# A change to a kernel

A Trainium2 kernel in raw Bass. Each change is traced through the code before it is run; then its result is given, and at the end why.

## The inputs

From the reference program:

~~~python
kernel_name = 'mk_gnn_resnorm_d4_gnn_r64_21f854'
~~~

The reference program's inputs, by name, type and shape:

~~~text
x: float32 [100000, 64]
src: int32 [50000]
dst: int32 [50000]
edge_attr_16: float32 [50000, 16]
edge_type_32: int32 [50000]
edge_weight: float32 [50000]
edge_weight_n2: float32 [50000]
L0_gnn_Wq: float32 [4, 16, 16]
L0_gnn_Wk: float32 [4, 16, 16]
L0_gnn_Wv: float32 [4, 16, 16]
L1_gnn_l1_wq: float32 [64, 128]
L1_gnn_l1_bq: float32 [128]
L1_gnn_l1_wk: float32 [64, 128]
L1_gnn_l1_bk: float32 [128]
L1_gnn_l1_wv: float32 [64, 128]
L1_gnn_l1_bv: float32 [128]
L1_gnn_l1_ws: float32 [64, 64]
L1_gnn_l1_bs: float32 [64]
L1_gnn_l2_wq: float32 [64, 128]
L1_gnn_l2_bq: float32 [128]
L1_gnn_l2_wk: float32 [64, 128]
L1_gnn_l2_bk: float32 [128]
L1_gnn_l2_wv: float32 [64, 128]
L1_gnn_l2_bv: float32 [128]
L1_gnn_l2_ws: float32 [64, 64]
L1_gnn_l2_bs: float32 [64]
L2_gnn_basis: float32 [30, 64, 64]
L2_gnn_coeff: float32 [32, 30]
L2_gnn_self_weight: float32 [64, 64]
L2_gnn_bias: float32 [64]
L3_gnn_W_msg: float32 [2, 144, 128]
L3_gnn_b_msg: float32 [2, 128]
L3_gnn_W_ih: float32 [2, 192, 128]
L3_gnn_W_hh: float32 [2, 192, 64]
L3_gnn_b_ih: float32 [2, 192]
L3_gnn_b_hh: float32 [2, 192]
~~~

## The kernel

This version passes the check below. Parts that the changes do not touch are left out, as marked.

~~~python
from contextlib import ExitStack
import concourse.bass as bass
from concourse import mybir
F32 = mybir.dt.float32
I32 = mybir.dt.int32
ALU = mybir.AluOpType
ACT = mybir.ActivationFunctionType
AX = mybir.AxisListType.X
P = 128
SLOTS = 4
GROUP = P * SLOTS
ROWS = 8
CHUNK = P * ROWS
CROWS = 4
CCHUNK = P * CROWS
BIG = 1e30
NOWHERE = 1 << 20
EPS = 1e-5
# ... lines 19 to 24 stand in the diff
RANK_CHUNK = 896
ZCOLS = 3584
def wait(eng, sem, value):
# ... lines 28 to 51 stand in the diff
    def __call__(self, ins):
        self.n += 1
        ins.then_inc(self.sem, 1)
        self.eng.wait_ge(self.sem, self.n)
def gnn_kernel(nc, x, src, dst, attr, etype, ew, ew2, Wq0, Wk0, Wv0, wq, bq, wk, bk, wv, bv, ws, bs,
               basis, coeff, self_w, rel_bias, Wmsg, bmsg, Wih, Whh, bih, bhh, out):
    N, D = x.shape
    E = src.shape[0]
    NA = attr.shape[1]
    H0, FH = Wq0.shape[0], Wq0.shape[1]
    H1 = wq[0].shape[1] // D
    NREL, NB = coeff.shape
    NPAIR = NREL // 2
# ... lines 65 to 67 left out
    EP = NG * GROUP
    EC = EP // P
    NCH = -(-N // CHUNK)
    NCH += NCH % 2
    NP = NCH * CHUNK
    NCC = NP // CCHUNK
    AW = D + 32
    EW = D + NA + 1
    PARTS, REST = E // EC, E % EC
    LAST_PARTS = (N - (NCH - 1) * CHUNK) // ROWS
# ... lines 78 to 84 stand in the diff
        prep_only = ExitStack()
        def sb(name, shape, dt=F32, life=ctx):
            return life.enter_context(nc.sbuf_tensor(name, shape, dt))
        def sem(name):
            return ctx.enter_context(nc.semaphore(name))
        def pair(name, shape, dt=F32, n=2):
            return [sb(f"{name}{k}", shape, dt) for k in range(n)]
        def sems(name, n=2):
            return [sem(f"{name}{k}") for k in range(n)]
# ... lines 94 to 98 left out
        aggw = dram("aggw", (NP, AW))
        meta_d, attr_d = dram("meta_d", (EP, META)), dram("attr_d", (EP, NA))
        srec_d, satt_d, key_d = dram("srec_d", (EP, META)), dram("satt_d", (EP, NA)), dram("key_d", (EP,))
        srcf_d, type_d, same_d = (dram(n, (EP,)) for n in ("srcf_d", "type_d", "same_d"))
        tgt_d = dram("tgt_d", (EP + 2,))
        logit_d, coef_d = dram("logit_d", (H1, EP)), dram("coef_d", (H1, EP))
        xst_d = dram("xst_d", (NG, D, GROUP))
        relw_d = dram("relw_d", (NREL, D * D))
# ... lines 107 to 112 stand in the diff
        qkv_w = sb("qkv_w", [D, 3 * D])
        wk_t, wq_t = pair("wk_t", [P, P]), pair("wq_t", [P, P])
        wv_t = pair("wv_t", [D, P])
# ... lines 116 to 121 stand in the diff
        rel_id = sb("rel_id", [P, NPAIR])
        gate_w = pair("gate_w", [P, GI])
# ... lines 124 to 130 stand in the diff
        flag, flag_i = sb("flag", [P, 1]), sb("flag_i", [1, 1], I32)
        sc_a, sc_b, sc_c = (sb(n, [P, H1, EC]) for n in ("sc_a", "sc_b", "sc_c"))
        end_col, in_col = sb("end_col", [P, H1]), sb("in_col", [P, H1])
        end_row, in_row = sb("end_row", [H1, P]), sb("in_row", [H1, P + 1])
        def once(name, shape, dt=F32):
            return sb(name, shape, dt, prep_only)
# ... lines 137 to 159 left out
        sameb = epair("sameb", [P, GROUP])
# ... lines 161 to 163 left out
        prod = epair("prod", [P, GROUP])
# ... lines 165 to 167 left out
        eq = epair("eq", [P, SLOTS, GROUP])
        junk = esb("junk", [P, SLOTS, GROUP])
        cnt, gap, shift = epair("cnt", [P, SLOTS]), epair("gap", [P, SLOTS]), epair("shift", [P, SLOTS])
        q_t, qk_t, msg_t = epair("q_t", [P, SLOTS, D]), epair("qk_t", [P, SLOTS, D]), epair("msg_t", [P, SLOTS, D])
# ... lines 172 to 181 stand in the diff
        ps = ctx.enter_context(nc.psum_tensor("ps", [P, 8, 512], F32))
        phase_done = sem("phase_done")
        ends_of = {}
        def phase_end(eng, name):
            n = ends_of.setdefault(name, len(ends_of) + 1)
            eng.drain().then_inc(phase_done, 1)
            eng.wait_ge(phase_done, 5 * n)
        def steady(eng):
            eng.wait_ge(const_ready, 1)
        def spread(flat, parts):
            return flat.unsqueeze(0).broadcast_to([parts, flat.shape[0]])
        def group_of(flat, i, k):
            return flat[bass.ds((UNROLL * i + k) * GROUP, GROUP)]
# ... lines 195 to 198 left out
        def slot_of(t, j):
            return t.rearrange("f (p j) -> f j p", j=SLOTS)[:, j, :]
        const_ready, in_ready, w_ready, dve_step = (sem(n) for n in ("const_ready", "in_ready", "w_ready", "dve_step"))
        raw_ready, pe_turned, act_moved, rel_stored = (
            sem(n) for n in ("raw_ready", "pe_turned", "act_moved", "rel_stored"))
        w_late = sem("w_late")
        agg0_zero, tables_zero = sem("agg0_zero"), sem("tables_zero")
        flag_sum, flag_set = sem("flag_sum"), sem("flag_set")
        sort_key, sort_in, sort_counted, sort_staged, sort_put, sort_back = (
            sem(n) for n in ("sort_key", "sort_in", "sort_counted", "sort_staged", "sort_put", "sort_back"))
        tgt_stored, tgt_in, recs_stored = sem("tgt_stored"), sem("tgt_in"), sem("recs_stored")
        end_ready, end_turned = sem("end_ready"), sem("end_turned")
        said = {}
        def consts(pool):
            g = nc.gpsimd
            n = [0]
            def const(ins):
                n[0] += 1
# ... lines 217 to 224 stand in the diff
            const(g.memset(stops[0:1, 0:1], -1.0))
            const(g.memset(stops[0:1, 1:2], -2.0))
            said["blank"] = n[0]
            const(g.affine_select(out=ident[:], in_=ident[:], compare_op=ALU.not_equal, fill=1.0, base=0,
                                  pattern=[[-1, P]], channel_multiplier=1))
            const(g.affine_select(out=later[:], in_=later[:], compare_op=ALU.is_gt, fill=0.0, base=0,
                                  pattern=[[-1, SLOTS], [1, GROUP]], channel_multiplier=-SLOTS))
            const(g.memset(head_sum[0:D, 0:1], float(D) ** -0.5))
            const(g.memset(head_sum[D:P, 1:2], float(D) ** -0.5))
            const(g.iota(trash[:], pattern=[[1, SLOTS]], base=NP, channel_multiplier=SLOTS,
                         allow_small_or_imprecise_dtypes=True))
            const(g.iota(rel_id[0:D, :], pattern=[[2, NPAIR]], base=0, channel_multiplier=0,
                         allow_small_or_imprecise_dtypes=True))
            const(g.iota(rel_id[D:P, :], pattern=[[2, NPAIR]], base=1, channel_multiplier=0,
# ... lines 239 to 246 stand in the diff
            sp.wait_ge(const_ready, said["blank"])
            for t, flat, at in ((dst_i, dst, 0), (src_i, src, 0), (type_i, etype, 0), (w1_t, ew, 0),
                                (w2_t, ew2, 0), (next_i, dst, 1)):
                sp.dma_start(t[0:PARTS, :], flat[at:at + PARTS * EC].rearrange("(p c) -> p c", c=EC)) \
# ... lines 251 to 255 left out
            sp.dma_start(att[PARTS:PARTS + 1, 0:REST, :], attr[PARTS * EC:E, :].unsqueeze(0)).then_inc(in_ready, 16)
            n = [0]
            def put(to, of):
                n[0] += 1
                with nc.allow_non_contiguous_dma(reason="small weights"):
                    sp.dma_start(to, of).then_inc(w_ready, 16)
# ... lines 262 to 328 left out
        def prep_scalar(act):
# ... lines 330 to 337 left out
            for r in range(2):
# ... lines 339 to 343 left out
                a.copy(whhT[r][:], ps[0:D, 2, 0:GI]).then_inc(act_moved, 1)
                act.wait_ge(pe_turned, 2 * r + 2)
                a.copy(gate_w[r][:], ps[:, 3, 0:GI])
                a.copy(gate_v[r][0:NA + 1, 0:GI], ps[0:NA + 1, 4, 0:GI]).then_inc(act_moved, 1)
            act.wait_ge(pe_turned, 5)
            a.copy(coeffT[:], ps[0:NB, 5, 0:NREL]).then_inc(act_moved, 1)
            for c in range(NBC):
                act.wait_ge(pe_turned, 6 + c)
                a.copy(relw_t[:, 512 * c:512 * (c + 1)], ps[0:NREL, 6 + c % 2, :]).then_inc(act_moved, 1)
        rec_i = rec[:].bitcast(I32)
# ... lines 354 to 361 stand in the diff
            st(v.tensor_copy(rec[:, :, M_DSTF], dst_i[:]))
            st(v.tensor_copy(rec[:, :, M_TYPE], type_i[:]))
            st(v.tensor_copy(rec_i[:, :, M_SRC], src_i[:]))
# ... lines 365 to 372 left out
        def unsorted(eng):
            eng.wait_ge(flag_set, 1)
# ... lines 375 to 493 left out
        def order_tensor(pe):
            pe.wait_ge(dve_step, said["ends"])
            for kind in range(4):
                mm = nc.tensor.transpose(ps[0:H1, 0, kind * P:(kind + 1) * P], ends2[:, kind, :], ident[:])
            mm.then_inc(ends_turned, 1)
            seg_scan_tensor(pe, 0, True)
        def order_sync(sp):
# ... lines 501 to 511 left out
            sp.wait_ge(dve_step, said["records"])
            sp.dma_start(flat(same_d), psame[:]).then_inc(recs_stored, 16)
            sp.dma_start(meta_d.rearrange("(p c) k -> p c k", c=EC), rec[:]).then_inc(recs_stored, 16)
# ... lines 515 to 521 stand in the diff
            uses += [(f"e1{r}", NG, dict(loaded=1, gathered=2 * SLOTS, kept=1, extra=1)),
                     (f"e2{r}", NG, dict(loaded=3 + H1, scattered=SLOTS)),
                     (f"n{1 + r}", NCH, dict(loaded=2 + r, stored=1))]
# ... lines 525 to 543 stand in the diff
        def record(k, m):
            return lambda j: meta[k][:, j, m:m + 1].bitcast(I32)
        def rows_of(k):
            return lambda j: idx[k][:, j:j + 1]
        def gather(pool, to, table, column, done):
            steady(pool)
            for j in range(SLOTS):
                nc.gpsimd.indirect_dma_start(
                    to[:, j, 0:D] if to.shape[2] != D else to[:, j, :], None, table,
                    bass.IndirectOffsetOnAxis(ap=column(j), axis=0)).then_inc(done, 16)
        def evac(out_, in_):
            return nc.scalar.copy(out_, in_)
        e0_turned, e0_copied, e0_qkv, e0_q, e0_qk, e0_al, e0_aw, e0_msg, e0_eq, e0_cnt, e0_shift, e0_idx, e0_sum, \
            e0_out = (sem(f"e0_{n}") for n in ("turned", "copied", "qkv", "q", "qk", "al", "aw", "msg", "eq", "cnt",
# ... lines 558 to 560 left out
        def e0_sync(sp):
            def load(i, k):
# ... lines 563 to 566 left out
                sp.dma_start(meta[k][:], group_rec(i, k)).then_inc(loaded[k], 16)
                sp.dma_start(rowb[k][:], spread(group_of(srcf_d, i, k), P)).then_inc(loaded[k], 16)
# ... lines 569 to 571 left out
        def e0_gpsimd(pool):
            pool.wait_ge(agg0_zero, 16 * (NP * D // (P * ZCOLS) + 1))
            def take(i, k):
                pool.wait_ge(loaded[k], landed("loaded", "e0", i, k))
                wait(pool, e0_turned, nth(0, i - 1, k))
                gather(pool, rows[k], x[:, :], record(k, M_DST), gathered[k])
            def give(i, k):
                pool.wait_ge(e0_out, nth(0, i, k))
                pool.wait_ge(e0_idx, nth(0, i, k))
                wait(pool, scattered[k - 1], landed("scattered", "e0", i if k else i - 1, (k - 1) % UNROLL))
                steady(pool)
                for j in range(SLOTS):
                    nc.gpsimd.indirect_dma_start(
                        agg0[:, :], bass.IndirectOffsetOnAxis(ap=idx[k][:, j:j + 1], axis=0),
                        outd[k][:, j, :], None, compute_op=ALU.add).then_inc(scattered[k], 16)
            pipeline(pool, NG, take, (3, give))
            wait_all(pool, "scattered", "e0")
        def e0_tensor(pe):
            t = nc.tensor
            def front(i, k):
                pe.wait_ge(gathered[k], landed("gathered", "e0", i, k))
                wait(pe, e0_copied, nth(0, i, k) - 2)
                steady(pe)
                for j in range(SLOTS):
                    mm = t.transpose(ps[0:D, k % 2, j * P:(j + 1) * P], rows[k][:, j, 0:D], ident[:])
                mm.then_inc(e0_turned, 1)
            def middle(i, k):
# ... lines 599 to 602 left out
                for j in range(SLOTS):
                    mm = t.matmul(qkv_ps[k % 2][:, j, 0:3 * D], turn[k][0:D, j * P:(j + 1) * P], qkv_w[:],
                                  start=True, stop=True)
                mm.then_inc(e0_qkv, 1)
            def back(i, k):
# ... lines 608 to 611 left out
                for j in range(SLOTS):
                    for m in range(SLOTS):
                        mm = t.matmul(ps[:, 6 + k % 2, j * D:(j + 1) * D], slot_of(eq[k][:, m, :], j),
# ... lines 615 to 617 left out
        def e0_scalar(act):
            def front(i, k):
# ... lines 620 to 626 left out
            def back(i, k):
# ... lines 628 to 670 left out
            sem(f"e1_{n}") for n in ("turned", "copied", "qk", "k", "prod", "sum", "logit"))
        def e1_sync(sp, r):
            def load(i, k):
# ... lines 674 to 684 left out
        def e1_tensor(pe, r):
            t = nc.tensor
            def front(i, k):
# ... lines 688 to 690 left out
                for j in range(SLOTS):
                    mm = t.transpose(ps[:, k % 2, j * P:(j + 1) * P], rows[k][:, j, :], ident[:])
# ... lines 693 to 698 left out
            def back(i, k):
# ... lines 700 to 703 left out
        def e1_scalar(act, r):
            def front(i, k):
# ... lines 706 to 718 left out
            def back(i, k):
# ... lines 720 to 775 left out
        def e2_sync(sp, r):
            def load(i, k):
# ... lines 778 to 789 left out
        def e2_tensor(pe, r):
            t = nc.tensor
            def front(i, k):
# ... lines 793 to 795 left out
            def back(i, k):
# ... lines 797 to 799 left out
                for j in range(SLOTS):
                    mm = t.matmul(ps[:, 2 + k % 2, j * D:(j + 1) * D], slot_of(scan[k][:], j), head_mean[:],
# ... lines 802 to 804 left out
        def run_scan(dve, i, k, rows_, of, done, r):
            dve.wait_ge(done, nth(r, i, k) - 1) if not (isinstance(i, int) and nth(r, i, k) == 1) else None
            nc.vector.tensor_tensor_scan(scan[k][0:rows_, :], sameb[k][0:rows_, :], of,
                                         scan[k - 1][0:rows_, GROUP - 1:GROUP], ALU.mult, ALU.add) \
              .then_inc(done, 1)
# ... lines 810 to 820 left out
        def e2_scalar(act, r):
            def back(i, k):
# ... lines 823 to 827 left out
        def e2_gpsimd(pool, r):
# ... lines 829 to 833 left out
            wait_all(pool, "scattered", f"e2{r}")
        e3_twice, e3_turned, e3_copied, e3_masked, e3_used, e3_msg, e3_scan, e3_sum, e3_out, e3_idx = (
            sem(f"e3_{n}") for n in ("twice", "turned", "copied", "masked", "used", "msg", "scan", "sum", "out", "idx"))
        def e3_sync(sp):
            def load(i, k):
                wait(sp, gathered[k], landed("gathered", "e3", i - 1, k))
                steady(sp)
                wait(sp, e3_scan, nth(0, i - 1, k))
                steady(sp)
                wait(sp, e3_out, nth(0, i - 1, k))
# ... lines 844 to 850 stand in the diff
                pool.wait_ge(loaded[k], landed("loaded", "e3", i, k))
                wait(pool, e3_turned, nth(0, i - 1, k))
                gather(pool, rows[k], x2[:, :], record(k, M_SRC), gathered[k])
# ... lines 854 to 857 left out
            wait_all(pool, "scattered", "e3")
        def e3_tensor(pe):
            t = nc.tensor
            def front(i, k):
# ... lines 862 to 864 left out
                for j in range(SLOTS):
                    mm = t.transpose(ps[:, k % 2, j * P:(j + 1) * P], rows[k][:, j, :], ident[:])
                mm.then_inc(e3_turned, 1)
# ... lines 868 to 883 stand in the diff
            def front(i, k):
                act.wait_ge(gathered[k], landed("gathered", "e3", i, k))
                evac(rows[k][:, :, D:P], rows[k][:, :, 0:D]).then_inc(e3_twice, 1)
                act.wait_ge(e3_turned, nth(0, i, k))
                wait(act, e3_used, NPAIR * nth(0, i - 1, k))
                evac(in_order(turn[k][:]), to_row(ps[:, k % 2, :])).then_inc(e3_copied, 1)
            pipeline(act, NG, front)
        def e3_vector(dve):
            v = nc.vector
            def mask(i, k):
                dve.wait_ge(e3_copied, nth(0, i, k))
                dve.wait_ge(loaded[k], landed("loaded", "e3", i, k))
                for m in range(NPAIR):
                    if m >= 4:
                        dve.wait_ge(e3_used, (nth(0, i, k) - 1) * NPAIR + m - 3)
                    else:
                        wait(dve, e3_used, (nth(0, i, k) - 1) * NPAIR + m - 3)
                    v.scalar_tensor_tensor(prod[m % UNROLL][:], rowb[k][:], rel_id[:, m:m + 1], turn[k][:],
                                           ALU.is_equal, ALU.mult).then_inc(e3_masked, 1)
# ... lines 903 to 909 stand in the diff
                dve.wait_ge(e3_sum, nth(0, i, k))
                dve.wait_ge(e3_idx, nth(0, i, k))
                v.tensor_tensor(outd[k][:], ps[:, 4 + k % 2, 0:SLOTS * D].rearrange("p (j d) -> p j d", j=SLOTS),
                                meta[k][:, :, M_RDEG].unsqueeze(2).broadcast_to([P, SLOTS, D]), ALU.mult) \
                 .then_inc(e3_out, 1)
            pipeline(dve, NG, (1, mask), (2, add), (3, back))
        e4_turned, e4_copied, e4_scan, e4_sum, e4_out, e4_idx = (
            sem(f"e4_{n}") for n in ("turned", "copied", "scan", "sum", "out", "idx"))
        def e4_sync(sp, r):
            def load(i, k):
# ... lines 920 to 923 left out
                wait(sp, gathered[k], landed("gathered", f"e4{r}", i - 1, k))
# ... lines 925 to 943 left out
        def e4_tensor(pe, r):
            t = nc.tensor
            def front(i, k):
# ... lines 947 to 949 left out
                for j in range(SLOTS):
                    mm = t.transpose(ps[0:AW, k % 2, j * P:(j + 1) * P], roww[k][:, j, :], ident[:])
                mm.then_inc(e4_turned, 1)
            def back(i, k):
# ... lines 954 to 956 left out
                for j in range(SLOTS):
                    mm = t.transpose(ps[:, 2 + k % 2, j * AW:(j + 1) * AW], slot_of(scan[k][0:AW, :], j),
# ... lines 959 to 961 left out
        def e4_scalar(act, r):
            def front(i, k):
                act.wait_ge(e4_turned, nth(r, i, k))
                wait(act, e4_scan, nth(r, i - 1, k))
                evac(in_order(turn[k][0:AW, :]), to_row(ps[0:AW, k % 2, :])).then_inc(e4_copied, 1)
            def back(i, k):
                act.wait_ge(e4_sum, nth(r, i, k))
                wait(act, scattered[k], landed("scattered", f"e4{r}", i - 1, k))
# ... lines 970 to 972 left out
        def e4_vector(dve, r):
            def add(i, k):
                dve.wait_ge(e4_copied, nth(r, i, k))
                dve.wait_ge(loaded[k], landed("loaded", f"e4{r}", i, k))
                wait(dve, e4_sum, nth(r, i - 1, k))
                run_scan(dve, i, k, AW, turn[k][0:AW, :], e4_scan, r)
                wait(dve, scattered[k], landed("scattered", f"e4{r}", i - 1, k))
# ... lines 980 to 989 stand in the diff
            return sum(HAS_LINEAR[:r]) * NCH + UNROLL * i + k + 1
        def nd_nrm(r, i, k):
            return sum(HAS_NORM[:r]) * NCH + UNROLL * i + k + 1
        def chunk_of(table, i, k, parts=P):
            return table[bass.ds((UNROLL * i + k) * CHUNK, parts * ROWS), :].rearrange("(p c) d -> p c d", c=ROWS)
        def node_sync(sp, r, a, g, res):
            def load(i, k):
                wait(sp, nd_y, nd(r, i - 1, k))
                last = r == 0 and isinstance(i, int) and UNROLL * i + k == NCH - 1
                parts = LAST_PARTS if last else P
                for t, of in ((node_a[k], a), (node_g[k], g), (node_r[k], res)):
                    if of is not None:
                        n = parts if of is x else P
                        sp.dma_start(t[0:n], chunk_of(of, i, k, n)).then_inc(loaded[k], 16)
            pipeline(sp, NCH, load)
        def node_tensor(pe, r):
            t = nc.tensor
            w, b = lin_w[r - 1], lin_b[r - 1]
            def front(i, k):
                pe.wait_ge(loaded[k], landed("loaded", f"n{r}", i, k))
                wait(pe, nd_copied, nd_lin(r, i, k) - 2)
                for c in range(0, ROWS, 2):
                    mm = t.transpose(ps[:, k % 2, c * D:(c + 2) * D], node_a[k][:, c:c + 2, :].rearrange("p c d -> p (c d)"),
                                     ident[:])
                mm.then_inc(nd_turned, 1)
            def back(i, k):
                pe.wait_ge(nd_copied, nd_lin(r, i, k))
                wait(pe, nd_y, nd(r, i, k) - 2)
                t.matmul(ps[:, 2 + k % 2, :], ones_row[:], b[:], start=True, stop=False, skip_group_check=True)
                for c in range(0, ROWS, 2):
                    mm = t.matmul(ps[:, 2 + k % 2, c * D:(c + 2) * D], node_t[k][:, c:c + 2, :].rearrange("p c d -> p (c d)"),
                                  w[:], start=False, stop=True, skip_group_check=True)
                mm.then_inc(nd_mm, 1)
            pipeline(pe, NCH, front, back)
        def node_scalar(act, r):
            def front(i, k):
                act.wait_ge(nd_turned, nd_lin(r, i, k))
                wait(act, nd_mm, nd_lin(r, i - 1, k))
                evac(node_t[k][:].rearrange("p c d -> p (c d)"), ps[:, k % 2, :]).then_inc(nd_copied, 1)
            def square(i, k):
# ... lines 1030 to 1036 stand in the diff
                y = node_y[k] if HAS_NORM[r] else node_o[k]
                dve.wait_ge(loaded[k], landed("loaded", f"n{r}", i, k))
                if not HAS_NORM[r]:
                    wait(dve, stored[k], landed("stored", f"n{r}", i - 1, k))
                if HAS_LINEAR[r]:
                    dve.wait_ge(nd_mm, nd_lin(r, i, k))
                mm = ps[:, 2 + k % 2, :].rearrange("p (c d) -> p c d", d=D)
                if r == 0:
                    v.tensor_tensor(y[:], node_r[k][:], node_g[k][:], ALU.add).then_inc(nd_y, 1)
                elif r == 1:
                    v.tensor_tensor(y[:], mm, node_g[k][:], ALU.add).then_inc(nd_y, 1)
                else:
                    v.tensor_tensor(node_p[k][:], mm, node_g[k][:], ALU.add).then_inc(nd_part, 1)
                    dve.wait_ge(nd_part, (r - 2) * NCH + UNROLL * i + k + 1)
                    v.tensor_tensor(y[:], node_p[k][:], node_r[k][:] if r == 2 else node_a[k][:], ALU.add) \
                     .then_inc(nd_y, 1)
                if HAS_NORM[r]:
                    center(dve, k, y, nd_y, nd(r, i, k), nd_nrm(r, i, k))
# ... lines 1055 to 1063 stand in the diff
            dve.wait_ge(y_ready, ready)
            v.tensor_reduce(node_s[k][:, 0:rows_], y[:], AX, ALU.add).then_inc(nd_s, 1)
            dve.wait_ge(nd_s, n)
            v.scalar_tensor_tensor(node_c[k][:, 0:rows_, :], node_s[k][:, 0:rows_].unsqueeze(2).broadcast_to([P, rows_, D]),
                                   -1.0 / D, y[:], ALU.mult, ALU.add).then_inc(nd_c, 1)
        def variance(dve, k, rows_, n):
            dve.wait_ge(nd_q, n)
            nc.vector.tensor_reduce(node_v[k][:, 0:rows_], node_q[k][:, 0:rows_, :], AX, ALU.add).then_inc(nd_v, 1)
# ... lines 1072 to 1078 stand in the diff
                pool.wait_ge(nd_w, done[0])
                steady(pool)
            pool.wait_ge(nd_v, n)
            steady(pool)
            step(g.tensor_scalar(var, node_v[k][:, 0:rows_], D * EPS, None, ALU.add))
            step(g.tensor_scalar(root_.bitcast(I32), var.bitcast(I32), -0.5, float(0x5f3759df), ALU.mult, ALU.add))
            for _ in range(NEWTON):
                step(g.tensor_tensor(work, root_, root_, ALU.mult))
                step(g.tensor_tensor(work, work, var, ALU.mult))
# ... lines 1088 to 1097 stand in the diff
            def store(i, k):
                if HAS_NORM[r]:
                    pool.wait_ge(nd_o, nd_nrm(r, i, k))
                else:
# ... lines 1102 to 1136 stand in the diff
                k = u % 2
                pe.wait_ge(gc_dh, gc(r, i, u))
                wait(pe, gc_copied, gc(r, i, u) - 2)
                for c in range(CROWS):
                    t.transpose(ps[:, k % 2, c * P:(c + 1) * P], cell_in[u][:, c, 0:P], ident[:])
                    mm = t.transpose(ps[0:96, 2 + k % 2, c * P:(c + 1) * P], cell_in[u][:, c, P:P + 96], ident[:])
                mm.then_inc(gc_turned, 1)
            def gates(i, u):
                k = u % 2
                pe.wait_ge(gc_copied, gc(r, i, u))
                wait(pe, gc_pre, gc(r, i, u) - 2)
                for c in range(CROWS):
                    t.matmul(gate_ps[k][:, c, :], cell_u[k][:, c * P:(c + 1) * P], gate_v[r][:],
                             start=True, stop=False, skip_group_check=True)
# ... lines 1151 to 1157 stand in the diff
                k = u % 2
                act.wait_ge(gc_turned, gc(r, i, u))
                wait(act, gc_mm, gc(r, i, u) - 2)
                evac(cell_t[k][:], ps[:, k % 2, :])
                evac(cell_u[k][:], ps[0:96, 2 + k % 2, :]).then_inc(gc_copied, 1)
            def gates(i, u):
                k = u % 2
                act.wait_ge(gc_mm, gc(r, i, u))
                wait(act, gc_zd, gc(r, i, u) - 2)
                a.activation(cell_rz[k][:], gate_ps[k][:, :, 0:2 * D], ACT.Sigmoid).then_inc(gc_rz, 1)
            def new(i, u):
                k = u % 2
                act.wait_ge(gc_pre, gc(r, i, u))
                wait(act, gc_h, gc(r, i, u) - 2)
# ... lines 1172 to 1181 stand in the diff
                dve.wait_ge(loaded[u], landed("loaded", f"c{r}", i, u))
                v.tensor_tensor(cell_in[u][:, :, 0:D], cell_in[u][:, :, H_AT:H_AT + D],
                                cell_in[u][:, :, DEG_AT:DEG_AT + 1].broadcast_to([P, CROWS, D]), ALU.mult) \
                 .then_inc(gc_dh, 1)
            def gates(i, u):
                k = u % 2
                dve.wait_ge(gc_rz, gc(r, i, u))
                v.tensor_tensor(cell_q[k][:], cell_rz[k][:, :, 0:D], gate_ps[k][:, :, GI:GI + D], ALU.mult) \
                 .then_inc(gc_rn, 1)
                dve.wait_ge(gc_rn, gc(r, i, u))
                wait(dve, gc_n, gc(r, i, u) - 2)
                v.tensor_tensor(cell_p[k][:], cell_q[k][:], gate_ps[k][:, :, 2 * D:GI], ALU.add).then_inc(gc_pre, 1)
            def finish(i, u):
                k = u % 2
                to = cell_o[u] if r == 0 else cell_h[k]
                dve.wait_ge(gc_n, gc(r, i, u))
                v.tensor_tensor(cell_d[k][:], cell_in[u][:, :, H_AT:H_AT + D], cell_n[k][:], ALU.subtract) \
                 .then_inc(gc_d, 1)
                dve.wait_ge(gc_d, gc(r, i, u))
                v.tensor_tensor(cell_z[k][:], cell_rz[k][:, :, D:2 * D], cell_d[k][:], ALU.mult).then_inc(gc_zd, 1)
                dve.wait_ge(gc_zd, gc(r, i, u))
                if r == 0:
                    wait(dve, stored[u], landed("stored", "c0", i - 1, u))
                v.tensor_tensor(to[:], cell_n[k][:], cell_z[k][:], ALU.add).then_inc(gc_h, 1)
                if r == 1:
# ... lines 1207 to 1237 stand in the diff
        @block.gpsimd
        def _(pool):
            consts(pool)
            sort_gpsimd(pool)
# ... lines 1242 to 1264 left out
        def _(dve):
# ... lines 1266 to 1293 left out
        def _(sp):
# ... lines 1295 to 1321 left out
        def _(pe):
# ... lines 1323 to 1347 left out
        def _(act):
# ... lines 1349 to 1396 left out
~~~

## The check

Each version is built for the chip and then run in the instruction-level simulator with its race detector on. The run must end, and the outputs must be finite and agree with the reference within bounds. A version can fail by a data race, a semaphore race, a deadlock, NaN or inf, wrong values, a read of memory that it has not written, or a refusal by the build. The simulator fills memory that was never written with NaN and refuses most reads of bytes that still belong to an earlier tile.

## Change 1, to the kernel above

~~~diff
--- before.py
+++ after.py
@@ -19,6 +19,7 @@
 META = 8
 M_SRC, M_DST, M_LAST, M_W, M_SRCF, M_DSTF, M_RDEG, M_TYPE = range(META)
 UNROLL = 4
+CELL_UNROLL = 8
 PEEL = 2
 NEWTON = 3
 ROOT_STEPS = 2 + 4 * NEWTON
@@ -28,24 +29,24 @@
     if isinstance(value, int) and value <= 0:
         return
     eng.wait_ge(sem, value)
-def pipeline(eng, items, *stages, tail=0):
+def pipeline(eng, items, *stages, unroll=UNROLL):
     stages = [s if isinstance(s, tuple) else (n, s) for n, s in enumerate(stages)]
-    loops = items // UNROLL - tail
+    loops = items // unroll
     def step(i, u):
         for d, stage in stages:
-            back = -((u - d) // UNROLL)
+            back = -((u - d) // unroll)
             at = i - back
-            if isinstance(at, int) and not 0 <= UNROLL * i + u - d < items:
+            if isinstance(at, int) and not 0 <= unroll * i + u - d < items:
                 continue
-            stage(at, u - d + back * UNROLL)
+            stage(at, u - d + back * unroll)
     for i in range(PEEL):
-        for u in range(UNROLL):
+        for u in range(unroll):
             step(i, u)
     with eng.Fori(PEEL, loops) as i:
-        for u in range(UNROLL):
+        for u in range(unroll):
             step(i, u)
-    for n in range(UNROLL * loops, items + max(d for d, _ in stages)):
-        step(n // UNROLL, n % UNROLL)
+    for n in range(unroll * loops, items + max(d for d, _ in stages)):
+        step(n // unroll, n % unroll)
 class Steps:
     def __init__(self, eng, sem):
         self.eng, self.sem, self.n = eng, sem, 0
@@ -78,7 +79,7 @@
     C_FULL, C_PARTS = N // CCHUNK, N % CCHUNK // CROWS
     NBC = D * D // 512
     assert (N - (NCH - 1) * CHUNK) % ROWS == 0 and 0 < LAST_PARTS <= P and N % CROWS == 0
-    assert D == 64 and H0 * FH == D and H1 * D == P and NA == 16 and NCC % 4 == 0 and REST > 1
+    assert D == 64 and H0 * FH == D and H1 * D == P and NA == 16 and NCC % CELL_UNROLL and C_FULL // CELL_UNROLL == NCC // CELL_UNROLL and REST > 1
     assert N + NOWHERE < 1 << 24 and EP % RANK_CHUNK == 0 and NP * D % (P * ZCOLS) == 0
     ctx = ExitStack()
     with ctx:
@@ -107,6 +108,7 @@
         ident = sb("ident", [P, P])
         later = sb("later", [P, SLOTS, GROUP])
         trash = sb("trash", [P, SLOTS])
+        eps_col = sb("eps_col", [P, 1])
         ones_row, ones_col = sb("ones_row", [1, P]), sb("ones_col", [P, 1])
         stops = sb("stops", [1, 2])
         zeros = sb("zeros", [P, ZCOLS])
@@ -116,6 +118,7 @@
         bias_t = sb("bias_t", [P, 2, 3])
         head_sum = sb("head_sum", [P, H1])
         head_mean = sb("head_mean", [P, D])
+        half_sum = sb("half_sum", [P, D])
         lin_w = pair("lin_w", [P, P], n=3)
         lin_b = pair("lin_b", [1, ROWS * D], n=3)
         rel_w = sb("rel_w", [P, NPAIR, D])
@@ -124,7 +127,6 @@
         gate_v = pair("gate_v", [96, 4 * D])
         roww = pair("roww", [P, SLOTS, AW], n=UNROLL)
         scan = pair("scan", [P, GROUP], n=UNROLL)
-        cell_in = pair("cell_in", [P, CROWS, D + AW + D], n=4)
         psame, nsame, pneg, nneg = (sb(n, [P, EC]) for n in ("psame", "nsame", "pneg", "nneg"))
         ends2 = sb("ends2", [P, 4, H1])
         ends_row = sb("ends_row", [H1, 4, P])
@@ -172,10 +174,15 @@
         al_t, aw_t = epair("al_t", [P, SLOTS, H0]), epair("aw_t", [P, SLOTS, H0])
         logit = epair("logit", [H1, GROUP])
         edge_only.close()
-        node_a, node_g, node_r = (pair(n, [P, ROWS, D], n=UNROLL) for n in ("node_a", "node_g", "node_r"))
-        node_t, node_p, node_y = (pair(n, [P, ROWS, D], n=UNROLL) for n in ("node_t", "node_p", "node_y"))
-        node_c, node_q, node_o = (pair(n, [P, ROWS, D], n=UNROLL) for n in ("node_c", "node_q", "node_o"))
+        node_c, node_q = (pair(n, [P, ROWS, D], n=UNROLL) for n in ("node_c", "node_q"))
         node_s, node_v, node_i = (pair(n, [P, ROWS], n=UNROLL) for n in ("node_s", "node_v", "node_i"))
+        node_e, node_w = (pair(n, [P, ROWS], n=UNROLL) for n in ("node_e", "node_w"))
+        node_only = ExitStack()
+        node_a, node_g, node_r, node_t, node_p, node_y, node_o = (
+            [sb(f"{n}{k}", [P, ROWS, D], F32, node_only) for k in range(UNROLL)]
+            for n in ("node_a", "node_g", "node_r", "node_t", "node_p", "node_y", "node_o"))
+        node_only.close()
+        cell_in = pair("cell_in", [P, CROWS, D + AW + D], n=CELL_UNROLL)
         cell_t, cell_u = pair("cell_t", [P, CROWS * P]), pair("cell_u", [96, CROWS * P])
         cell_rz = pair("cell_rz", [P, CROWS, 2 * D])
         H_AT, S_AT, E_AT, DEG_AT = D + AW, D, 2 * D, 2 * D + NA
@@ -217,8 +224,8 @@
                 ins.then_inc(const_ready, 1)
                 pool.wait_ge(const_ready, n[0])
             const(g.memset(zeros[:], 0.0))
-            blank = [(ident, 0.0), (later, 1.0), (ones_row, 1.0), (ones_col, 1.0), (qkv_w, 0.0), (head_sum, 0.0)]
-            blank += [(t, 0.0) for t in wk_t + wq_t + gate_v + lin_w + roww + cell_in + scan]
+            blank = [(ident, 0.0), (later, 1.0), (ones_row, 1.0), (ones_col, 1.0), (eps_col, EPS), (qkv_w, 0.0), (head_sum, 0.0)]
+            blank += [(t, 0.0) for t in wk_t + wq_t + gate_v + lin_w + roww + scan]
             blank += [(dst_i, N), (next_i, N), (src_i, 0), (type_i, 0), (w1_t, 0.0), (w2_t, 0.0), (att, 0.0)]
             for t, v in blank:
                 const(g.memset(t[:], v))
@@ -239,8 +246,6 @@
                          allow_small_or_imprecise_dtypes=True))
             for t in roww:
                 const(g.memset(t[:, :, D + NA:D + NA + 1], 1.0))
-            for t in cell_in:
-                const(g.memset(t[:, :, DEG_AT + 1:DEG_AT + 3], 1.0))
             said["const"] = n[0]
         N_LOADS = 14
         def prep_sync(sp):
@@ -354,8 +359,8 @@
         def prep_vector(dve, st):
             v = nc.vector
             dve.wait_ge(const_ready, said["const"])
-            st(v.tensor_tensor(head_mean[:], ident[:, 0:D], ident[:, D:P], ALU.add))
-            st(v.tensor_scalar(head_mean[:], head_mean[:], 1.0 / H1, None, ALU.mult))
+            st(v.tensor_tensor(half_sum[:], ident[:, 0:D], ident[:, D:P], ALU.add))
+            st(v.tensor_scalar(head_mean[:], half_sum[:], 1.0 / H1, None, ALU.mult))
             dve.wait_ge(in_ready, 16 * N_LOADS)
             st(v.tensor_tensor(rec[:, :, M_W], w1_t[:], w2_t[:], ALU.mult))
             st(v.tensor_copy(rec[:, :, M_SRCF], src_i[:]))
@@ -515,7 +520,7 @@
             sp.wait_ge(recs_stored, 80)
         def nth(r, i, k):
             return r * NG + UNROLL * i + k + 1
-        kinds = {n: sems(n, UNROLL) for n in ("loaded", "gathered", "scattered", "stored", "kept", "extra")}
+        kinds = {n: sems(n, CELL_UNROLL) for n in ("loaded", "gathered", "scattered", "stored", "kept", "extra")}
         loaded, gathered, scattered, stored, kept, extra = kinds.values()
         uses = [("e0", NG, dict(loaded=2, gathered=SLOTS, scattered=SLOTS)), ("n0", NCH, dict(loaded=2, stored=1))]
         for r in range(2):
@@ -525,19 +530,20 @@
         uses += [("e3", NG, dict(loaded=3, gathered=SLOTS, scattered=SLOTS)), ("n3", NCH, dict(loaded=2, stored=1))]
         for r in range(2):
             uses += [(f"e4{r}", NG, dict(loaded=3, gathered=SLOTS, scattered=SLOTS)),
-                     (f"c{r}", NCC, dict(loaded=2, stored=1, extra=r))]
-        base, total = {}, {(kind, k): 0 for kind in kinds for k in range(UNROLL)}
-        for phase, items, counts in uses:
+                     (f"c{r}", NCC, dict(loaded=2, stored=1, extra=r), CELL_UNROLL)]
+        base, total = {}, {(kind, k): 0 for kind in kinds for k in range(CELL_UNROLL)}
+        for phase, items, counts, *unroll in uses:
+            slots = unroll[0] if unroll else UNROLL
             for kind, n in counts.items():
-                for k in range(UNROLL):
-                    mine = len(range(k, items, UNROLL))
+                for k in range(slots):
+                    mine = len(range(k, items, slots))
                     base[kind, phase, k] = (total[kind, k], n, mine)
                     total[kind, k] += n * mine
         def landed(kind, phase, i, k):
             before, n, _ = base[kind, phase, k]
             return 16 * (before + n * (i + 1))
         def wait_all(eng, kind, phase):
-            for k in range(UNROLL):
+            for k in [k for k in range(CELL_UNROLL) if (kind, phase, k) in base]:
                 eng.wait_ge(kinds[kind][k], landed(kind, phase, base[kind, phase, k][2] - 1, k))
         def two(k):
             return k % 2
@@ -844,7 +850,7 @@
                 steady(sp)
                 sp.dma_start(meta[k][:], group_rec(i, k)).then_inc(loaded[k], 16)
                 sp.dma_start(rowb[k][:], spread(group_of(type_d, i, k), P)).then_inc(loaded[k], 16)
-                sp.dma_start(sameb[k][0:D, :], spread(group_of(same_d, i, k), D)).then_inc(loaded[k], 16)
+                sp.dma_start(sameb[k][:], spread(group_of(same_d, i, k), P)).then_inc(loaded[k], 16)
             pipeline(sp, NG, load)
         def e3_gpsimd(pool):
             def take(i, k):
@@ -868,16 +874,18 @@
             def middle(i, k):
                 wait(pe, e3_scan, nth(0, i, k) - 2)
                 for m in range(NPAIR):
+                    half = m % 2
                     pe.wait_ge(e3_masked, (nth(0, i, k) - 1) * NPAIR + m + 1)
-                    mm = t.matmul(ps[0:D, 2 + k % 2, :], rel_w[:, m, :], prod[m % UNROLL][:],
-                                  start=(m == 0), stop=(m == NPAIR - 1))
+                    mm = t.matmul(ps[half * D:(half + 1) * D, 2 + k % 2, :], rel_w[:, m, :], prod[m % UNROLL][:],
+                                  start=(m < 2), stop=(m >= NPAIR - 2))
                     mm.then_inc(e3_used, 1)
             def back(i, k):
                 pe.wait_ge(e3_scan, nth(0, i, k))
                 wait(pe, e3_out, nth(0, i, k) - 2)
                 steady(pe)
                 for j in range(SLOTS):
-                    mm = t.transpose(ps[:, 4 + k % 2, j * D:(j + 1) * D], slot_of(scan[k][0:D, :], j), ident[0:D, 0:D])
+                    mm = t.matmul(ps[:, 4 + k % 2, j * D:(j + 1) * D], slot_of(scan[k][:], j), half_sum[:],
+                                  start=True, stop=True)
                 mm.then_inc(e3_sum, 1)
             pipeline(pe, NG, (0, front), (1, middle), (2, back))
         def e3_scalar(act):
@@ -903,7 +911,7 @@
             def add(i, k):
                 dve.wait_ge(e3_used, NPAIR * nth(0, i, k))
                 wait(dve, e3_sum, nth(0, i - 1, k))
-                run_scan(dve, i, k, D, ps[0:D, 2 + k % 2, :], e3_scan, 0)
+                run_scan(dve, i, k, P, ps[:, 2 + k % 2, :], e3_scan, 0)
             def back(i, k):
                 wait(dve, scattered[k], landed("scattered", "e3", i - 1, k))
                 v.tensor_copy(idx[k][:], meta[k][:, :, M_LAST].bitcast(I32)).then_inc(e3_idx, 1)
@@ -980,10 +988,9 @@
                 nc.vector.tensor_copy(idx[k][:], meta[k][:, :, M_LAST].bitcast(I32)).then_inc(e4_idx, 1)
             pipeline(dve, NG, add)
         HAS_LINEAR, HAS_NORM = (0, 1, 1, 1), (1, 0, 1, 1)
-        nd_turned, nd_copied, nd_mm, nd_part, nd_y, nd_s, nd_c, nd_q, nd_v, nd_i, nd_o = (
-            sem(f"nd_{n}") for n in ("turned", "copied", "mm", "part", "y", "s", "c", "q", "v", "i", "o"))
+        nd_turned, nd_copied, nd_mm, nd_part, nd_y, nd_s, nd_c, nd_q, nd_v, nd_i, nd_o, nd_e = (
+            sem(f"nd_{n}") for n in ("turned", "copied", "mm", "part", "y", "s", "c", "q", "v", "i", "o", "e"))
         nd_w = sem("nd_w")
-        node_e, node_w = (pair(n, [P, ROWS], n=UNROLL) for n in ("node_e", "node_w"))
         def nd(r, i, k):
             return r * NCH + UNROLL * i + k + 1
         def nd_lin(r, i, k):
@@ -1030,7 +1037,13 @@
                 act.wait_ge(nd_c, nd_nrm(r, i, k))
                 wait(act, nd_v, nd_nrm(r, i - 1, k))
                 nc.scalar.activation(node_q[k][:], node_c[k][:], ACT.Square).then_inc(nd_q, 1)
-            pipeline(act, NCH, *([(0, front)] if HAS_LINEAR[r] else []), *([(2, square)] if HAS_NORM[r] else []))
+            def root(i, k):
+                act.wait_ge(nd_v, nd_nrm(r, i, k))
+                wait(act, nd_i, nd_nrm(r, i - 1, k))
+                nc.scalar.activation(node_e[k][:], node_v[k][:], ACT.Sqrt, bias=eps_col[:, 0:1], scale=1.0 / D) \
+                  .then_inc(nd_e, 1)
+            pipeline(act, NCH, *([(3, root)] if HAS_NORM[r] else []), *([(0, front)] if HAS_LINEAR[r] else []),
+                     *([(2, square)] if HAS_NORM[r] else []))
         def node_vector(dve, r):
             v = nc.vector
             def add(i, k):
@@ -1055,9 +1068,11 @@
             def spread_of(i, k):
                 variance(dve, k, ROWS, nd_nrm(r, i, k))
             def scale(i, k):
+                dve.wait_ge(nd_e, nd_nrm(r, i, k))
+                v.reciprocal(node_i[k][:], node_e[k][:]).then_inc(nd_i, 1)
                 wait(dve, stored[k], landed("stored", f"n{r}", i - 1, k))
-                norm(dve, k, node_o[k], nd_nrm(r, i, k))
-            pipeline(dve, NCH, *([(3, scale), (2, spread_of), (1, add)] if HAS_NORM[r] else [(1, add)]))
+                norm(dve, k, node_o[k], nd_nrm(r, i, k), 1.0)
+            pipeline(dve, NCH, *([(4, scale), (2, spread_of), (1, add)] if HAS_NORM[r] else [(1, add)]))
         def center(dve, k, y, y_ready, ready, n):
             v = nc.vector
             rows_ = y.shape[1]
@@ -1072,7 +1087,7 @@
         def inverse_root(pool, k, rows_, n):
             g = nc.gpsimd
             var, root_, work = (t[k][:, 0:rows_] for t in (node_e, node_i, node_w))
-            done = [(n - 1) * ROOT_STEPS]
+            done = [(n - 1 - sum(HAS_NORM) * NCH) * ROOT_STEPS]
             def step(ins):
                 done[0] = done[0] + 1
                 ins.then_inc(nd_w, 1)
@@ -1088,10 +1103,10 @@
                 step(g.tensor_scalar(work, work, -0.5, 1.5, ALU.mult, ALU.add))
                 step(g.tensor_tensor(root_, root_, work, ALU.mult))
             g.engine_nop().then_inc(nd_i, 1)
-        def norm(dve, k, to, n):
+        def norm(dve, k, to, n, factor):
             rows_ = to.shape[1]
             dve.wait_ge(nd_i, n)
-            nc.vector.scalar_tensor_tensor(to[:], node_c[k][:, 0:rows_, :], float(D) ** 0.5,
+            nc.vector.scalar_tensor_tensor(to[:], node_c[k][:, 0:rows_, :], factor,
                                            node_i[k][:, 0:rows_].unsqueeze(2).broadcast_to([P, rows_, D]),
                                            ALU.mult, ALU.mult).then_inc(nd_o, 1)
         def node_gpsimd(pool, r, to):
@@ -1102,35 +1117,41 @@
                     pool.wait_ge(nd_y, nd(r, i, k))
                 steady(pool)
                 pool.dma_start(chunk_of(to, i, k), node_o[k][:]).then_inc(stored[k], 16)
-            def root(i, k):
-                wait(pool, nd_o, nd_nrm(r, i - 1, k))
-                inverse_root(pool, k, ROWS, nd_nrm(r, i, k))
-            pipeline(pool, NCH, *([root, store] if HAS_NORM[r] else [store]))
+            pipeline(pool, NCH, store)
             wait_all(pool, "stored", f"n{r}")
         gc_dh, gc_turned, gc_copied, gc_mm, gc_rz, gc_rn, gc_pre, gc_n, gc_d, gc_zd, gc_h, gc_y = (
             sem(f"gc_{n}") for n in ("dh", "turned", "copied", "mm", "rz", "rn", "pre", "n", "d", "zd", "h", "y"))
+        gc_blank = sem("gc_blank")
         cell_n, cell_p, cell_d, cell_z = (pair(n, [P, CROWS, D]) for n in ("cell_n", "cell_p", "cell_d", "cell_z"))
         cell_q, cell_h, cell_y = (pair(n, [P, CROWS, D]) for n in ("cell_q", "cell_h", "cell_y"))
-        cell_o = pair("cell_o", [P, CROWS, D], n=UNROLL)
-        cell_r = pair("cell_r", [P, CROWS, D], n=4)
+        cell_o = pair("cell_o", [P, CROWS, D], n=CELL_UNROLL)
+        cell_r = pair("cell_r", [P, CROWS, D], n=CELL_UNROLL)
         gate_ps = [ps[:, 4 + 2 * k:6 + 2 * k, :].rearrange("p b n -> p (b n)").rearrange("p (c n) -> p c n", c=CROWS)
                    for k in range(2)]
         def gc(r, i, u):
-            return r * NCC + UNROLL * i + u + 1
+            return r * NCC + CELL_UNROLL * i + u + 1
         def cell_chunk(table, i, u, parts=P):
-            return table[bass.ds((UNROLL * i + u) * CCHUNK, parts * CROWS), :].rearrange("(p c) d -> p c d", c=CROWS)
+            return table[bass.ds((CELL_UNROLL * i + u) * CCHUNK, parts * CROWS), :].rearrange("(p c) d -> p c d", c=CROWS)
+        def cell_blank(pool, r):
+            n = 2 * CELL_UNROLL * r
+            for t in cell_in:
+                for at, to, value in ((DEG_AT + 1, DEG_AT + 3, 1.0), (DEG_AT + 3, H_AT, 0.0)):
+                    n += 1
+                    nc.gpsimd.memset(t[:, :, at:to], value).then_inc(gc_blank, 1)
+                    pool.wait_ge(gc_blank, n)
         def cell_sync(sp, r, h):
+            sp.wait_ge(gc_blank, 2 * CELL_UNROLL * (r + 1))
             def load(i, u):
-                wait(sp, gc_h, gc(r, i, u) - 4)
+                wait(sp, gc_h, gc(r, i, u) - CELL_UNROLL)
                 steady(sp)
                 sp.dma_start(cell_in[u][:, :, H_AT:H_AT + D], cell_chunk(h, i, u)).then_inc(loaded[u], 16)
-                sp.dma_start(cell_in[u][:, :, S_AT:S_AT + EW], aggw[bass.ds((UNROLL * i + u) * CCHUNK, CCHUNK), 0:EW]
+                sp.dma_start(cell_in[u][:, :, S_AT:S_AT + EW], aggw[bass.ds((CELL_UNROLL * i + u) * CCHUNK, CCHUNK), 0:EW]
                              .rearrange("(p c) d -> p c d", c=CROWS)).then_inc(loaded[u], 16)
                 if r == 1:
-                    wait(sp, gc_y, UNROLL * i + u + 1 - 4)
+                    wait(sp, gc_y, CELL_UNROLL * i + u + 1 - CELL_UNROLL)
                     steady(sp)
                     sp.dma_start(cell_r[u][:], cell_chunk(x3, i, u)).then_inc(extra[u], 16)
-            pipeline(sp, NCC, load)
+            pipeline(sp, NCC, load, unroll=CELL_UNROLL)
         def cell_tensor(pe, r):
             t = nc.tensor
             def turn_in(i, u):
@@ -1151,7 +1172,7 @@
                     mm = t.matmul(gate_ps[k][:, c, 0:GI], cell_t[k][:, c * P:(c + 1) * P], gate_w[r][:],
                                   start=False, stop=True, skip_group_check=True)
                 mm.then_inc(gc_mm, 1)
-            pipeline(pe, NCC, turn_in, gates)
+            pipeline(pe, NCC, turn_in, gates, unroll=CELL_UNROLL)
         def cell_scalar(act, r):
             a = nc.scalar
             def copy(i, u):
@@ -1172,10 +1193,10 @@
                 a.activation(cell_n[k][:], cell_p[k][:], ACT.Tanh).then_inc(gc_n, 1)
             def square(i, u):
                 k = u % 2
-                act.wait_ge(nd_c, sum(HAS_NORM) * NCH + UNROLL * i + u + 1)
-                wait(act, nd_v, sum(HAS_NORM) * NCH + UNROLL * i + u + 1 - 2)
+                act.wait_ge(nd_c, sum(HAS_NORM) * NCH + CELL_UNROLL * i + u + 1)
+                wait(act, nd_v, sum(HAS_NORM) * NCH + CELL_UNROLL * i + u + 1 - 2)
                 a.activation(node_q[k][:, 0:CROWS, :], node_c[k][:, 0:CROWS, :], ACT.Square).then_inc(nd_q, 1)
-            pipeline(act, NCC, copy, gates, new, *([square] if r == 1 else []))
+            pipeline(act, NCC, copy, gates, new, *([(4, square)] if r == 1 else []), unroll=CELL_UNROLL)
         def cell_vector(dve, r):
             v = nc.vector
             def scale_in(i, u):
@@ -1207,31 +1228,32 @@
                     dve.wait_ge(gc_h, gc(r, i, u))
                     dve.wait_ge(extra[u], landed("extra", "c1", i, u))
                     v.tensor_tensor(cell_y[k][:], cell_h[k][:], cell_r[u][:], ALU.add).then_inc(gc_y, 1)
-                    center(dve, k, cell_y[k], gc_y, UNROLL * i + u + 1, sum(HAS_NORM) * NCH + UNROLL * i + u + 1)
+                    center(dve, k, cell_y[k], gc_y, CELL_UNROLL * i + u + 1, sum(HAS_NORM) * NCH + CELL_UNROLL * i + u + 1)
             def scale(i, u):
                 k = u % 2
                 wait(dve, stored[u], landed("stored", "c1", i - 1, u))
-                norm(dve, k, cell_o[u], sum(HAS_NORM) * NCH + UNROLL * i + u + 1)
+                norm(dve, k, cell_o[u], sum(HAS_NORM) * NCH + CELL_UNROLL * i + u + 1, float(D) ** 0.5)
             def spread_of(i, u):
-                variance(dve, u % 2, CROWS, sum(HAS_NORM) * NCH + UNROLL * i + u + 1)
-            pipeline(dve, NCC, *([(4, spread_of)] if r == 1 else []), (0, scale_in), (2, gates), (3, finish),
-                     *([(4, scale)] if r == 1 else []))
+                variance(dve, u % 2, CROWS, sum(HAS_NORM) * NCH + CELL_UNROLL * i + u + 1)
+            pipeline(dve, NCC, *([(5, spread_of)] if r == 1 else []), (0, scale_in), (2, gates), (3, finish),
+                     *([(6, scale)] if r == 1 else []), unroll=CELL_UNROLL)
         def cell_gpsimd(pool, r, to):
+            cell_blank(pool, r)
             def store(i, u):
                 if r == 0:
                     pool.wait_ge(gc_h, gc(r, i, u))
                     steady(pool)
                     pool.dma_start(cell_chunk(to, i, u), cell_o[u][:]).then_inc(stored[u], 16)
                     return
-                pool.wait_ge(nd_o, sum(HAS_NORM) * NCH + UNROLL * i + u + 1)
-                n = UNROLL * i + u if isinstance(i, int) else 0
+                pool.wait_ge(nd_o, sum(HAS_NORM) * NCH + CELL_UNROLL * i + u + 1)
+                n = CELL_UNROLL * i + u if isinstance(i, int) else 0
                 parts = P if n < C_FULL else C_PARTS if n == C_FULL else 0
                 if parts:
                     pool.dma_start(cell_chunk(to, i, u, parts), cell_o[u][0:parts]).then_inc(stored[u], 16)
             def root(i, u):
-                wait(pool, nd_o, sum(HAS_NORM) * NCH + UNROLL * i + u + 1 - 2)
-                inverse_root(pool, u % 2, CROWS, sum(HAS_NORM) * NCH + UNROLL * i + u + 1)
-            pipeline(pool, NCC, *([store] if r == 0 else [(3, root), (5, store)]), tail=0 if r == 0 else 2)
+                wait(pool, nd_o, sum(HAS_NORM) * NCH + CELL_UNROLL * i + u + 1 - 2)
+                inverse_root(pool, u % 2, CROWS, sum(HAS_NORM) * NCH + CELL_UNROLL * i + u + 1)
+            pipeline(pool, NCC, *([store] if r == 0 else [(3, root), (5, store)]), unroll=CELL_UNROLL)
             wait_all(pool, "stored", f"c{r}")
         conv_in = (x1, h1)
         block = ctx.enter_context(nc.Block())
~~~

### Trace

1. Inventory of the diff, in order.
 - `CELL_UNROLL = 8`; `pipeline` takes `unroll` and loses `tail`.
 - The shape assert now tests NCC and C_FULL against 8.
 - New `eps_col` and `half_sum`. `cell_in` becomes 8 buffers and moves after `node_only.close()`, so it and the cell tensors allocated after it share bytes with node_a, g, r, t, p, y and o.
 - `cell_in` leaves the constants; `cell_blank` and `gc_blank` arrive.
 - The six semaphore kinds grow to 8 slots; `uses`, `base` and `wait_all` follow.
 - e3: two 64-row halves in banks 2 and 3, a scan over P rows, a summing matmul with `half_sum`.
 - Node norm: ACT Sqrt into node_e, DVE reciprocal into node_i, scale at stage 4; Pool `root` removed; `nd_w` rebased.
 - Cells: unroll 8; in c1 square stays at 4, `spread_of` moves to 5, `scale` to 6.

2. Trip counts. The passing assert on ZCOLS makes NP a multiple of 7168, so NCH is a multiple of 14. As a small case, take NCH = 14, NCC = 28: 28 % 8 = 4, loops = 3, peel covers trips 0 and 1, Fori runs trip 2, and static steps start at 24. Could a partial chunk be stored as a full one inside the loop? C_FULL // 8 must equal NCC // 8, so C_FULL >= 24, and the loop's store at stage 5 reaches item 18 at most. The trips agree with the assert.

3. Semaphore accounting. With NCC = 28, slot k of c0 holds `len(range(k, 28, 8))` items: 4 for k = 0..3, 3 for k = 4..7. `landed` uses n * (i + 1) with i counted in octets, matching the increments. `wait_all` skips slots missing from `base`. Edge and node phases touch only slots 0..3. The extra 24 semaphores plus `nd_e` and `gc_blank` leave the visible count, roughly 136, under the 256 on the core, of which some are reserved.

4. `cell_in` coverage. D = 64, AW = 96, DEG_AT = 144, H_AT = 160. Columns 0:64 come from `scale_in`, 64:145 from the aggw load (EW = 81), 145:147 from the 1.0 memset, 147:160 from the 0.0 memset, 160:224 from the h load. The transposes read 0:128 and 128:224, all written. `cell_blank` makes 16 increments per r, and `cell_sync` waits for `2 * CELL_UNROLL * (r + 1)`, 16 then 32. Re-blanking in c1 covers whatever e41 leaves there. The phase order sits in lines left out; the stores that read node_o end with `wait_all`. Nothing printed leaves a byte unwritten.

5. e3. `ps[half * D:(half + 1) * D, 2 + k % 2, :]` with `start=(m < 2)`: the halves are partitions 0-63 and 64-127. The Trainium skill (PSUM) states that `first_mm` clears bits per bank and per 32-partition quadrant written, so m = 1 does not clear the bits of m = 0. The scan reads all P rows after `e3_used` reaches NPAIR times the item, and `sameb` is loaded for all P. `half_sum` is the sum of the two ident halves, so the matmul adds both halves of each target column. `half_sum` is written under its own name before `head_mean` reads it.

6. Node norm hazards. For item m, variance is on DVE at step m+2, Sqrt on ACT at m+3 after `nd_v`, reciprocal on DVE at m+4 after `nd_e`. The reuse of node_e is guarded by `wait(act, nd_i, nd_nrm(r, i - 1, k))`. node_v is rewritten at m+6, after DVE met `nd_e` for m at m+4. node_c[k] is rewritten by item m+4 at m+5; norm of m was issued at m+4, and `center` waits for DVE's own later results (`nd_y`, `nd_s`) before it writes, so four buffers are enough. Values: 1/sqrt(var/64 + EPS) with factor 1.0 equals the old 8/sqrt(var + 64·EPS). The cycle ACT root(s-3), DVE spread(s-3), ACT square at step s-1 runs backward in steps, so it closes without deadlock.

7. `nd_w`. Only c1's `inverse_root` increments it now, and `done` starts at (n - 1 - 3·NCH)·ROOT_STEPS, 0 for the first chunk. `nd_i` reaches 3·NCH through the DVE reciprocals in n0, n2 and n3, then continues through `engine_nop`. The counts agree.

8. c1 vector stages. The list is `(5, spread_of)`, `(0, scale_in)`, `(2, gates)`, `(3, finish)`, `(6, scale)`, in that issue order within a step. `finish` keeps `k = u % 2` and calls `center(dve, k, cell_y[k], ...)`, which writes `node_c[k][:, 0:rows_, :]`. `scale` also uses `k = u % 2`, and `norm` reads `node_c[k][:, 0:rows_, :]`. Does node_c[0] still hold item 0 when scale(0) runs?
 - Step 3: finish(0) writes node_c[0].
 - Step 5: spread_of(0), scale_in(5), gates(3), finish(2); finish(2) writes node_c[0] again.
 - Step 6: spread_of(1), scale_in(6), gates(4), finish(3), then scale(0), which reads node_c[0] holding item 2.
 Previously scale(0) ran at step 4, before finish(2) at step 5, so two buffers sufficed. node_c has four buffers, but c1 indexes it only with 0 and 1.

9. Could a wait stop finish(2) until norm(0)? `center` waits `y_ready` and `nd_s` only; `finish` waits `gc_n`, `gc_d`, `gc_zd`, `gc_h` and `extra`. None depends on `nd_o`. A dependence on it would in any case deadlock, since both are on DVE. Middle trip: m = 12, finish(14) at step 17, scale(12) at step 18, the same overwrite. Last: the last two items have no successor at +2, so only those two are right. Every earlier chunk of the final output receives chunk m+2's centered rows times chunk m's inverse root.

10. Is the overwrite a race or a finite error? Both accesses are on DVE. Between finish(2) and scale(0), DVE waits on its own later results (`gc_rn` in gates(4), `nd_s` in finish(3)), so the write has landed. ACT's square(0) is finished too: spread_of(0) waits `nd_q` before finish(2). node_v[0] is rewritten by spread_of(2) at step 7, after scale(0) has waited for root(0). The order is fixed, and the values are finite.

11. Deadlock check in c1. scale(m) waits `nd_i` of m; Pool root(m) waits `nd_v` of m and `nd_o` of m-2; square(m) waits `nd_c` of m and `nd_v` of m-2. Every one points to an earlier DVE step, and store(m) follows norm(m). The run can end.

12. Weighing. The new overlay, e3 and the node root hold on the printed lines. The node_c reuse in c1 is certain on every schedule, ordered, and reaches nearly all output rows. The forecast is a run that ends with finite but wrong outputs.

Verdict before the run: it gives wrong values (chance of passing: 4 in 100).

### Result

The version deadlocked.

~~~text
DeadlockException: Deadlock detected!
simulate(): machine quiescent with 6 timeline(s) still parked — deadlock:
  The program has branches, so an instruction said to be still to come may never run.
  Core 0: PL is stuck at I-355 (EventSemaphore, just before kernel.py:590): scattered7 (Sem151) is 0 and must be >= 64. Nothing found on this core adds to it.
  Core 0: PE is stuck at I-20118 (FusedRegOps, just before kernel.py:602): gathered0 (Sem136) is 128 and must be >= 192. PL I-390 (DMACopy, kernel.py:557) would add 16, but comes 15 instructions after I-355, where PL is stuck; 119 more instructions would add to it.
  Core 0: ACT is stuck at I-20167 (FusedRegOps, just before kernel.py:561): e0_turned (Sem176) is 8 and must be >= 9. PE I-12868 (Matmult, kernel.py:602) would add 1, but comes 5 instructions after I-20118, where PE is stuck; 5 more instructions would add to it.
  Core 0: SP is stuck at I-10318 (EventSemaphore, just before kernel.py:573): e0_msg (Sem183) is 7 and must be >= 8. DVE I-6032 (TensorTensor, kernel.py:671) would add 1, but comes 6 instructions after I-6015, where DVE is stuck; 6 more instructions would add to it.
  Core 0: DVE is stuck at I-6015 (TensorTensor, kernel.py:658): scattered0 (Sem144) is 64 and must be >= 128. PL I-358 (DMACopy, kernel.py:590) would add 16, but comes 2 instructions after I-355, where PL is stuck; 91 more instructions would add to it.
~~~

## Trying a fix

PL waits in `give` of e0 for `scattered7` to reach 64. For k = 0 the code takes `scattered[k - 1]`, the list's last entry, while its count uses slot `(k - 1) % UNROLL` = 3: 16 * 4 * (0 + 1) = 64 at i = 1. With `sems(n, CELL_UNROLL)` the last entry became slot 7, which nothing in e0 raises. SP, PE, ACT and DVE queue behind PL. `scattered` needs four entries again; only `loaded`, `stored` and `extra` serve the cells. Sizing the list mends every such index, likely also in left-out scatters. Step 3 missed this. A separate fault, hidden so far, is step 8's: c1's norm work alternates two buffers although `scale` moved to stage 6. Its indices therefore take `u % UNROLL`, using the four existing buffers.

~~~diff
--- before.py
+++ after.py
@@ -521,5 +521,6 @@
         def nth(r, i, k):
             return r * NG + UNROLL * i + k + 1
-        kinds = {n: sems(n, CELL_UNROLL) for n in ("loaded", "gathered", "scattered", "stored", "kept", "extra")}
+        kinds = {n: sems(n, CELL_UNROLL if n in ("loaded", "stored", "extra") else UNROLL)
+                 for n in ("loaded", "gathered", "scattered", "stored", "kept", "extra")}
         loaded, gathered, scattered, stored, kept, extra = kinds.values()
         uses = [("e0", NG, dict(loaded=2, gathered=SLOTS, scattered=SLOTS)), ("n0", NCH, dict(loaded=2, stored=1))]
@@ -1193,5 +1194,5 @@
                 a.activation(cell_n[k][:], cell_p[k][:], ACT.Tanh).then_inc(gc_n, 1)
             def square(i, u):
-                k = u % 2
+                k = u % UNROLL
                 act.wait_ge(nd_c, sum(HAS_NORM) * NCH + CELL_UNROLL * i + u + 1)
                 wait(act, nd_v, sum(HAS_NORM) * NCH + CELL_UNROLL * i + u + 1 - 2)
@@ -1229,11 +1230,12 @@
                     dve.wait_ge(extra[u], landed("extra", "c1", i, u))
                     v.tensor_tensor(cell_y[k][:], cell_h[k][:], cell_r[u][:], ALU.add).then_inc(gc_y, 1)
-                    center(dve, k, cell_y[k], gc_y, CELL_UNROLL * i + u + 1, sum(HAS_NORM) * NCH + CELL_UNROLL * i + u + 1)
+                    center(dve, u % UNROLL, cell_y[k], gc_y, CELL_UNROLL * i + u + 1,
+                           sum(HAS_NORM) * NCH + CELL_UNROLL * i + u + 1)
             def scale(i, u):
-                k = u % 2
+                k = u % UNROLL
                 wait(dve, stored[u], landed("stored", "c1", i - 1, u))
                 norm(dve, k, cell_o[u], sum(HAS_NORM) * NCH + CELL_UNROLL * i + u + 1, float(D) ** 0.5)
             def spread_of(i, u):
-                variance(dve, u % 2, CROWS, sum(HAS_NORM) * NCH + CELL_UNROLL * i + u + 1)
+                variance(dve, u % UNROLL, CROWS, sum(HAS_NORM) * NCH + CELL_UNROLL * i + u + 1)
             pipeline(dve, NCC, *([(5, spread_of)] if r == 1 else []), (0, scale_in), (2, gates), (3, finish),
                      *([(6, scale)] if r == 1 else []), unroll=CELL_UNROLL)
@@ -1253,5 +1255,5 @@
             def root(i, u):
                 wait(pool, nd_o, sum(HAS_NORM) * NCH + CELL_UNROLL * i + u + 1 - 2)
-                inverse_root(pool, u % 2, CROWS, sum(HAS_NORM) * NCH + CELL_UNROLL * i + u + 1)
+                inverse_root(pool, u % UNROLL, CROWS, sum(HAS_NORM) * NCH + CELL_UNROLL * i + u + 1)
             pipeline(pool, NCC, *([store] if r == 0 else [(3, root), (5, store)]), unroll=CELL_UNROLL)
             wait_all(pool, "stored", f"c{r}")
~~~

Index -1 of `scattered` is slot 3 again, the slot whose count is awaited, and `wait_all` touches only slots present in `base`. In c1, `finish` of item m+4 writes `node_c` at step m+7, after `scale` of m at m+6, so four buffers suffice. No SBUF is added and twelve semaphores go. Phases after e0 have not yet run; an overlay or e3 fault there remains the main risk. A pass is likely. Chance of passing: 83 in 100.

The patched version passed the check.

The run confirms that `scattered` at four entries ends the wait in e0 and that all later phases finish with right values; the patched version was not run on a chip. The patch cures the fault and gives up only entries that no printed `uses` entry counts. `give` still relies on the list's length: wrapping its index by `UNROLL` would mend that too. The c1 hunks were not tested alone. "likely also in left-out scatters" is a guess, since those lines are not printed.

## Why change 1 failed

A Python index of -1 means the last entry, so its slot depends on the list's length, while the threshold in `give` wraps by `UNROLL` whatever that length is. Before the change `sems(n, UNROLL)` made both name the same slot. A chip would hang too: the code provides no increment, and the Trainium skill's page on debugging hangs lists unsatisfiable semaphore waits as a cause.

For the second fault, a buffer may be rewritten only after its last reader has read it. `scale` at stage 4 kept to that with two buffers; at stage 6 it needs more.

The trace in hindsight. Step 3 failed. It said "Edge and node phases touch only slots 0..3", checking counts in `uses` and increments but not every index into the lengthened lists. The line with `scattered[k - 1]` is printed in `give`; evaluating it at k = 0 would have shown the slip. Step 11 looked for deadlock in c1 only, so its "The run can end" was false, and so was step 12's forecast of a run that ends. Step 1 also misread a stage: `square` in c1 did not stay at 4, since the old bare list put it at stage 3 and the diff moves it to 4.

The second fault of steps 8 and 9 follows from the code: `finish(2)` at step 5 overwrites `node_c[0]` before `scale(0)` at step 6. The failing run stopped in e0, so no run shows its effect. The patched version does not have it: it indexes c1's norm buffers by `u % UNROLL`, so `finish(4)` reuses that buffer at step 7, after `scale(0)`.

To carry over. When a change alters the length of a Python list of semaphores or buffers, evaluate every index into it, unchanged lines included, at the first slots and the last: a negative index silently counts from the new end.
